# A change to a kernel

A Trainium2 kernel in raw Bass. Each change is traced through the code before it is run; then its result is given, and at the end why.

## The inputs

The reference program's inputs, by name, type and shape:

~~~text
r_dense_t: float32 [512, 256]
ids: int32 [512, 26]
tbl_0: float32 [1000, 64]
tbl_1: float32 [125000, 64]
tbl_2: float32 [1000, 64]
tbl_3: float32 [12500, 64]
tbl_4: float32 [12500, 64]
tbl_5: float32 [12500, 64]
tbl_6: float32 [1000, 64]
tbl_7: float32 [12500, 64]
tbl_8: float32 [1000, 64]
tbl_9: float32 [1250, 64]
tbl_10: float32 [125000, 64]
tbl_11: float32 [1250, 64]
tbl_12: float32 [1250, 64]
tbl_13: float32 [1000, 64]
tbl_14: float32 [1000, 64]
tbl_15: float32 [1250, 64]
tbl_16: float32 [1000, 64]
tbl_17: float32 [1250, 64]
tbl_18: float32 [125000, 64]
tbl_19: float32 [1000, 64]
tbl_20: float32 [1250, 64]
tbl_21: float32 [1000, 64]
tbl_22: float32 [12500, 64]
tbl_23: float32 [1000, 64]
tbl_24: float32 [1000, 64]
tbl_25: float32 [1000, 64]
W_top1: float32 [768, 512]
b_top1: float32 [512]
W_top2: float32 [512, 256]
b_top2: float32 [256]
W_top3: float32 [256, 1]
L0_rec_Wd: float32 [128, 256]
L0_rec_gd: float32 [128]
L0_rec_bd: float32 [128]
L0_rec_Ws: float32 [128, 64]
L0_rec_gs: float32 [128]
L0_rec_bs: float32 [128]
L0_rec_Wsi: float32 [32, 26]
L0_rec_gsi: float32 [32]
L0_rec_bsi: float32 [32]
L0_rec_Wl: float32 [512, 528]
L0_rec_gl: float32 [512]
L0_rec_bl: float32 [512]
~~~

## The kernel

This version passes the check below. Parts that the changes do not touch are left out, as marked.

~~~python
from contextlib import ExitStack
import numpy as np
import concourse.bass as bass
from concourse import mybir
ALU = mybir.AluOpType
ACT = mybir.ActivationFunctionType
AX = mybir.AxisListType
F32 = mybir.dt.float32
I32 = mybir.dt.int32
P = 128
VOCAB = [1000, 125000, 1000, 12500, 12500, 12500, 1000, 12500, 1000, 1250, 125000, 1250, 1250, 1000,
         1000, 1250, 1000, 1250, 125000, 1000, 1250, 1000, 12500, 1000, 1000, 1000]
NF = len(VOCAB)
D = 64
EW = 128
PR = 32
B = 512
CHUNKS = B // P
HALF = P // 2
TILES = HALF * NF // P
QUARTERS = 4
QB = HALF // QUARTERS
SLOTS = CHUNKS * QUARTERS
SPAN = 6
MAXD = 512
USED = 384
DENSE = 256
H1 = 512
# ... lines 29 to 32 left out
KU = USED // P
KD = DENSE // P
EPS = 1e-5
def pair_pieces():
    pieces, at = [], 0
    for band in (0, 1, 3, 2):
        pair, end = BAND * BAND * band, PR * BAND
        while pair < end:
            number = min(end - pair, P - at % P)
# ... lines 42 to 45 left out
PIECES = pair_pieces()
KZ = PIECES[-1][0] + 1
# ... lines 48 to 54 left out
def mix_parts(q):
    parts = []
    for t in range(TILES):
        lo = max(q * QB, first_sample(t))
        hi = min((q + 1) * QB, (P * (t + 1) - 1) // NF + 1)
        if lo < hi:
            parts.append((t, lo - first_sample(t), lo - q * QB, hi - lo))
    return parts
PACK = {}
for _name, _width in (("eye", P), ("ws", EW), ("wsi", PR), ("gs", 1), ("gd", 1), ("bd", 1),
                      ("gl", USED // P), ("bl", USED // P), ("b1", H1 // P), ("b2", H2 // P), ("w3", H2 // P)):
    _at = max([end for _, end in PACK.values()], default=0)
    PACK[_name] = (_at, _at + _width)
PACKED = max(end for _, end in PACK.values())
PAIR_PACK = {}
for _name, _width in (("gsi_p", KZ), ("gsi_c", KZ), ("bsi_p", KZ), ("bsi_c", KZ), ("gsi_m", 1), ("is_p", KZ * MOMENTS),
                      ("is_c", KZ * MOMENTS)):
    _at = max([end for _, end in PAIR_PACK.values()], default=0)
    PAIR_PACK[_name] = (_at, _at + _width)
PAIR_COLUMNS = max(end for _, end in PAIR_PACK.values())
def tower(nc, table, ids, offs, small, row_w, owner, dense_t, wd_t, pairs, wl, w1, w2, z_dram, s_dram, out):
    with ExitStack() as ctx:
        def sb(name, shape, dt=F32):
            return ctx.enter_context(nc.sbuf_tensor(name, shape, dt))
        def psum(name, shape):
            return ctx.enter_context(nc.psum_tensor(name, shape, F32))
        def sem(name):
            return ctx.enter_context(nc.semaphore(name))
        turn_ps = psum("turn_ps", [P, 512])
        quad_ps = psum("quad_ps", [P, 512])
        mix_ps = psum("mix_ps", [P, 512])
        dots_ps = psum("dots_ps", [P, 512])
# ... lines 87 to 94 stand in the diff
        h1_ps = [quad_ps[:], mix_ps[:], proj_ps[:, 0, :], proj_ps[:, 1, :]]
        h2_ps = [o_ps[:], dots_ps[:]]
        h2_last_ps = o_turn_ps
# ... lines 98 to 108 left out
        f_sb = sb("f_sb", [P, 2, 2, 512])
        y_sq = sb("y_sq", [P, 2 * QB, PR])
        var_p = sb("var_p", [P, 2 * QB])
        std_p = sb("std_p", [P, 2 * QB])
        rstd_p = sb("rstd_p", [P, 2 * QB])
        feats = sb("feats", [P, 2, 2 * QB, PR + 2])
        z_mine = sb("z_mine", [P, CHUNKS, PR + 1, PR])
        moments = sb("moments", [MOMENTS, CHUNKS, 4, PR])
        z_pairs = sb("z_pairs", [P, KZ, 4, PR])
        moment_cols = sb("moment_cols", [MOMENTS, P])
        z_last = sb("z_last", [P, KZ, 4, PR])
        moment_last = sb("moment_last", [MOMENTS, P])
        small_sb = sb("small_sb", [P, PACKED])
        eye_sb, ws_sb, wsi_sb, gs_sb, gd_sb, bd_sb, gl_sb, bl_sb, b1_sb, b2_sb, w3_sb = (
# ... lines 123 to 126 left out
        wl_bias = sb("wl_bias", [P, KZ])
        pick_p = sb("pick_p", [P, KZ, MOMENTS])
        pick_c = sb("pick_c", [P, KZ, MOMENTS])
        pick = sb("pick", [P, KZ, MOMENTS])
        one_w = sb("one_w", [P, KZ])
# ... lines 132 to 146 left out
        proj_w = sb("proj_w", [P, EW])
# ... lines 148 to 153 left out
        x_rstd = sb("x_rstd", [P, B])
        x_unit = sb("x_unit", [P, B])
        x_sb = sb("x_sb", [P, B])
# ... lines 157 to 164 stand in the diff
        o_std = sb("o_std", [P, 1])
        o_rstd = sb("o_rstd", [P, 1])
        o_unit = sb("o_unit", [P, USED])
        o_sb = sb("o_sb", [P, KU, B])
        h1_dense = sb("h1_dense", [P, H1 // P, B])
        h1_sb = sb("h1_sb", [P, H1 // P, B])
        h2_sb = sb("h2_sb", [P, H2 // P, B])
        y_out = sb("y_out", [P, CHUNKS])
        ids_in, small_in, mixw_in, dense_in = sem("ids_in"), sem("small_in"), sem("mixw_in"), sem("dense_in")
        w1_in, wl_in, w2_in, out_done = sem("w1_in"), sem("wl_in"), sem("w2_in"), sem("out_done")
        pairs_in, w1_dense_in = sem("pairs_in"), sem("w1_dense_in")
        gathered = [[sem(f"gathered{chunk}_{q}") for q in range(QUARTERS)] for chunk in range(CHUNKS)]
        rows_ready = sem("rows_ready")
        consts = sem("consts")
        prep_dve, prep_pe, prep_act = sem("prep_dve"), sem("prep_pe"), sem("prep_act")
        turned, cols_ready, quad_done, var_ready, std_ready, unit_ready = (
            sem(n) for n in ("turned", "cols_ready", "quad_done", "var_ready", "std_ready", "unit_ready"))
        mixed, f_ready, projected, sq_ready, ssq_ready, stdp_ready = (
            sem(n) for n in ("mixed", "f_ready", "projected", "sq_ready", "ssq_ready", "stdp_ready"))
        y_ready, x_placed, dotted, z_saved, z_moved, z_last_moved = (
            sem(n) for n in ("y_ready", "x_placed", "dotted", "z_saved", "z_moved", "z_last_moved"))
        chain = sem("chain")
        prod_done, rstdn_done, rstdp_done = (sem(n) for n in ("prod_done", "rstdn_done", "rstdp_done"))
        xsum_done, xsum_saved, pick_ready, moment_done, moment_saved, moment_ready = (
            sem(n) for n in ("xsum_done", "xsum_saved", "pick_ready", "moment_done", "moment_saved", "moment_ready"))
        o_done, osq_done, ovar_done, ostd_done, orstd_done, o_scaled, o_turned, o_saved, x_ready, moments_ready = (
# ... lines 191 to 225 stand in the diff
            sp.dma_start(offs_sb[:], offs).then_inc(ids_in, 16)
            sp.dma_start(small_sb[:], small).then_inc(small_in, 16)
            sp.dma_start(wd_sb[:], wd_t).then_inc(dense_in, 16)
            sp.dma_start(dense_sb[:], dense_t).then_inc(dense_in, 16)
            sp.dma_start(w1_sb[:, KU:KU + KD, :], w1[:, KU:KU + KD, :]).then_inc(w1_dense_in, 16)
# ... lines 231 to 234 left out
            sp.dma_start(w1_sb[:, 0:KU, :], w1[:, 0:KU, :]).then_inc(w1_in, 16)
            for q in range(1, QUARTERS):
                sp.wait_ge(gathered[0][q], 32 * tiles_of(q)[1])
                begin, end = (q - 1) * KZ // 3, q * KZ // 3
                sp.dma_start(wl_sb[:, begin:end, :], wl[:, begin:end, :]).then_inc(wl_in, 16)
            sp.dma_start(w2_sb[:], w2).then_inc(w2_in, 16)
            def write_z(chunk):
                sp.wait_ge(z_saved, chunk * QUARTERS + QUARTERS)
                mine = z_mine[:, bass.ds(chunk, 1), :, :]
                sp.dma_start(z_dram[bass.ds(chunk, 1), :, :, :].rearrange("s b p n -> p (s b) n"),
                             mine[:, :, 1:PR + 1, :].rearrange("p s (b c) g -> p (s b) (c g)", b=BANDS)).then_inc(z_out, 16)
                sp.dma_start(s_dram[bass.ds(chunk, 1), :, :].rearrange("s p g -> p (s g)"),
                             mine[:, :, 0, :].rearrange("p s g -> p (s g)")).then_inc(z_out, 16)
                sp.wait_ge(z_out, chunk * 32 + 32)
            def read_z(chunk, pairs_on_rows, semaphore):
                for t, row, band, pair, number in PIECES:
                    sp.dma_start(pairs_on_rows[row:row + number, t, :, :],
                                 z_dram[bass.ds(chunk, 1), band, :, :].rearrange(
                                     "s (k p) (c g) -> (s p c) k g", k=4, g=PR)[pair:pair + number, :, :]
                                 ).then_inc(semaphore, 16)
                sp.dma_start(moments[0:PR, bass.ds(chunk, 1), :, :].rearrange("p s k g -> p (s k) g"),
                             s_dram[bass.ds(chunk, 1), :, :].rearrange("s (k p) g -> p (s k) g", k=4)
# ... lines 257 to 270 left out
        def _(pool):
            pool.memset(ones[:], 1.0).then_inc(consts, 1)
            pool.memset(eps[:], EPS).then_inc(consts, 1)
            pool.memset(gram[:], 0.0).then_inc(consts, 1)
# ... lines 275 to 282 stand in the diff
                            col = (chunk * TILES + t) * 2 + ab
                            pool.indirect_dma_start(
                                out=e_rows[:, chunk, t, D * ab:D * (ab + 1)], out_offset=None, in_=table,
                                in_offset=bass.IndirectOffsetOnAxis(ap=rows_sb[:, col:col + 1], axis=0),
                            ).then_inc(gathered[chunk][q], 16)
        @block.tensor
        def _(pe):
# ... lines 290 to 293 left out
            pe.transpose(turn_ps[:, 0:D], ws_c[:], eye_sb[0:D, 0:D]).then_inc(prep_pe, 1)
            pe.wait_ge(prep_act, 2)
            pe.matmul(mix_ps[:, 0:D], ws_rows[:].rearrange("p a d -> p (a d)"), ws_rows[:, 0, :], start=True,
                      stop=True).then_inc(prep_pe, 1)
            pe.wait_ge(prep_act, 3)
            pe.transpose(dots_ps[0:D, 0:EW], ws_grows[:], eye_sb).then_inc(prep_pe, 1)
            pe.wait_ge(dense_in, 32)
            pe.wait_ge(prep_dve, 3)
            for j in range(KD):
# ... lines 303 to 308 stand in the diff
                mm.then_inc(dense_done, 1)
            pe.wait_ge(w1_dense_in, 16)
# ... lines 311 to 347 stand in the diff
                    mm = pe.matmul(mix_ps[:, PR * at:PR * (at + number)], e_unit[:, t, :],
# ... lines 349 to 365 stand in the diff
                for g in range(2 * QB // 4):
                    for k in range(4):
                        f = feats[:, q % 2, 4 * g + k, :]
# ... lines 369 to 383 stand in the diff
                if is_last(chunk):
                    pairs_on_rows, moments_on_rows, bank = z_last, moment_last, o_last_ps
                    pe.wait_ge(z_last_moved, MOVES)
                    pe.wait_ge(cols_ready, SLOTS)
                else:
                    pairs_on_rows, moments_on_rows, bank = z_pairs, moment_cols, o_ps
                    pe.wait_ge(z_moved, chunk * MOVES + MOVES)
                    wait(pe, o_scaled, chunk)
                for c in part:
                    if c < KZ:
                        pe.matmul(bank[:], pairs_on_rows[:, c, :, :].rearrange("p k g -> p (k g)"), wl_sb[:, c, :],
                                  start=(c == 0), stop=False)
                    else:
                        pe.wait_ge(moments_ready, chunk + 1)
                        pe.matmul(bank[:], moments_on_rows[:], moment_w[:], start=False, stop=True).then_inc(o_done, 1)
# ... lines 399 to 432 stand in the diff
                    for j in range(H2 // P):
                        to = (h2_last_ps[:, P * j:P * (j + 1)] if turn else h2_ps[j][:, P * first:P * (first + number)])
                        mm = pe.matmul(to, w2_sb[:, c, P * j:P * (j + 1)],
                                       h1_sb[:, c, P * first:P * (first + number)],
                                       start=(c == 0 and not (turn and j)),
                                       stop=(c == H1 // P - 1), skip_group_check=True)
                        if c == H1 // P - 1:
                            mm.then_inc(h2_done, 1)
            def top_3(first, number, turn):
                pe.wait_ge(h2_ready, H2 // P * (turn + 1))
                for chunk in range(first, first + number):
                    for c in range(H2 // P):
# ... lines 445 to 458 stand in the diff
        @block.scalar
        def _(act):
            act.wait_ge(consts, 5)
# ... lines 462 to 464 left out
            for half in range(2):
                for ab in range(2):
                    last = act.copy(f_sb[D:P, half, ab, :].rearrange("p (b q) -> p b q", q=PR),
                                    quad_ps[D:P, 0:PR].unsqueeze(1).to_broadcast([P - D, QB, PR]))
            last.then_inc(prep_act, 1)
            act.wait_ge(prep_pe, 2)
            act.copy(ws_rows[:], turn_ps[:, 0:D].unsqueeze(1).to_broadcast([P, 2, D])).then_inc(prep_act, 1)
            act.activation(ws_grows[:], turn_ps[:, 0:D], ACT.Copy, scale=gs_sb[:, 0:1]).then_inc(prep_act, 1)
            act.wait_ge(prep_pe, 3)
            act.copy(gram[0:D, 0:D], mix_ps[0:D, 0:D])
            act.copy(gram[D:P, D:P], mix_ps[D:P, 0:D]).then_inc(prep_act, 1)
            act.wait_ge(prep_pe, 4)
            act.copy(proj_w[D:D + 1, :], ws_sb[D:D + 1, :])
            act.copy(proj_w[0:D, :], dots_ps[0:D, 0:EW]).then_inc(prep_act, 1)
            act.wait_ge(prep_pe, 5)
# ... lines 480 to 517 stand in the diff
                for ab in range(2):
# ... lines 519 to 526 stand in the diff
                         dots_ps[:, 0:(PR + 1) * n].rearrange("p (g c) -> p c g", c=PR + 1)).then_inc(z_saved, 1)
            def save_xsum():
                act.wait_ge(xsum_done, 1)
                act.copy(moments[PR:PR + 1, :, :, :].rearrange("p s k g -> p (s k g)"),
                         xsum_ps[PR:PR + 1, :]).then_inc(xsum_saved, 1)
            def save_moment_w():
                act.wait_ge(moment_done, 1)
                act.activation(moment_w[:], moment_ps, ACT.Copy, scale=gsi_m[0:MOMENTS, :]).then_inc(moment_saved, 1)
            def gain_wl(first, number):
                act.wait_ge(wl_mean_ready, 1)
                act.wait_ge(moment_done, 1)
# ... lines 538 to 548 stand in the diff
                else:
                    act.wait_ge(z_moved, chunk * MOVES + MOVES)
                    wait(act, o_done, chunk)
                act.copy((moment_last if is_last(chunk) else moment_cols)[:],
                         moments[:, bass.ds(chunk, 1), :, :].rearrange("p s k g -> p (s k g)")
                         ).then_inc(moments_ready, 1)
            def square_o(chunk):
                act.wait_ge(o_done, chunk + 1)
                act.activation(o_sq[:], (o_last_ps if is_last(chunk) else o_ps)[:], ACT.Square).then_inc(osq_done, 1)
            def root_o(chunk):
                act.wait_ge(ovar_done, chunk + 1)
                act.activation(o_std[:], o_var[:], ACT.Sqrt, bias=eps[:, 0:1], scale=1.0 / MAXD).then_inc(ostd_done, 1)
            def scale_o(chunk):
                act.wait_ge(orstd_done, chunk + 1)
# ... lines 563 to 592 stand in the diff
            save_o(CHUNKS - 1)
            relu_1(CHUNKS - 1, 1, 1)
# ... lines 595 to 597 left out
            act.copy(y_out[:], y_ps).then_inc(y_done, 1)
        @block.vector
        def _(dve):
# ... lines 601 to 605 left out
            def centre(out, in_, mean, width):
                link(dve.tensor_reduce(mean, in_, AX.X, ALU.add))
                link(dve.tensor_scalar(mean, mean, 1.0 / width, None, ALU.mult))
                return dve.tensor_tensor(out, in_, mean.unsqueeze(2).to_broadcast(list(in_.shape)), ALU.subtract)
            dve.wait_ge(ids_in, 32)
            dve.tensor_tensor(rows_sb[:], ids_sb[:], offs_sb[:], ALU.add).then_inc(rows_ready, 1)
# ... lines 612 to 621 left out
            dve.tensor_tensor(mixw_sb[:], row_w_sb[:].unsqueeze(2).to_broadcast(wide),
                              owner_sb[:].unsqueeze(3).to_broadcast(wide), ALU.mult).then_inc(prep_dve, 1)
            dve.wait_ge(prep_act, 7)
# ... lines 625 to 641 stand in the diff
                dve.tensor_tensor(e_prod[:, 0:2 * nt, :].rearrange("p a d -> p (a d)"), quad_ps[:, 0:P * nt],
# ... lines 643 to 650 stand in the diff
                dve.wait_ge(rstdp_done, s + 1)
                wait(dve, dotted, s - 1)
                for ab in range(2):
                    dve.tensor_tensor(feats[:, q % 2, QB * ab:QB * (ab + 1), 2:PR + 2],
# ... lines 655 to 663 stand in the diff
                wait(dve, mixed, s - QUARTERS + 1 + (q < QUARTERS - 1))
                dve.tensor_tensor(e_unit[:, t0:t0 + nt, :].rearrange("p t (a d) -> p (t a) d", d=D),
# ... lines 666 to 674 stand in the diff
                                  ALU.add).then_inc(wl_summed, 1)
                if first + number == KZ:
                    dve.wait_ge(wl_summed, 2)
                    link(dve.tensor_scalar(wl_mean[:], wl_mean[:], -1.0 / MAXD, None, ALU.mult))
                    dve.tensor_tensor(wl_bias[:], wl_mean[:], wl_gain[:], ALU.mult).then_inc(wl_mean_ready, 1)
            def choose_moments():
                dve.wait_ge(pairs_in, 16)
                shape = [P, KZ, MOMENTS]
                link(dve.tensor_tensor(pick_p[:], is_p.rearrange("p (k m) -> p k m", m=MOMENTS),
                                       bsi_c.unsqueeze(2).to_broadcast(shape), ALU.mult))
                link(dve.tensor_tensor(pick_c[:], is_c.rearrange("p (k m) -> p k m", m=MOMENTS),
                                       bsi_p.unsqueeze(2).to_broadcast(shape), ALU.mult))
                link(dve.tensor_tensor(pick[:], pick_p[:], pick_c[:], ALU.add))
                link(dve.tensor_tensor(one_w[:], bsi_p, bsi_c, ALU.mult))
                dve.tensor_scalar(pick[:, :, MOMENTS - 1], one_w[:], float(EW), None, ALU.mult).then_inc(pick_ready, 1)
                link(dve.tensor_tensor(wl_gain[:], gsi_p, gsi_c, ALU.mult))
            def centre_moment_w():
                dve.wait_ge(moment_saved, 1)
                link(dve.tensor_reduce(moment_mean[:], moment_w[:], AX.X, ALU.add))
                link(dve.tensor_scalar(moment_mean[:], moment_mean[:], 1.0 / MAXD, None, ALU.mult))
                dve.tensor_scalar(moment_w[:], moment_w[:], moment_mean[:, 0:1], None,
                                  ALU.subtract).then_inc(moment_ready, 1)
            def variance_o(chunk):
                dve.wait_ge(osq_done, chunk + 1)
                dve.tensor_reduce(o_var[:], o_sq[:], AX.X, ALU.add).then_inc(ovar_done, 1)
# ... lines 700 to 720 stand in the diff
    from concourse.bass_utils import run_bass_kernel_spmd
    a = {k: np.asarray(v) for k, v in inputs.items()}
# ... lines 723 to 726 left out
    order = np.arange(B).reshape(CHUNKS, 2, QUARTERS, QB // 4, 4).transpose(0, 4, 2, 1, 3).reshape(-1)
# ... lines 728 to 737 left out
    put("gl", columns(a["L0_rec_gl"][:USED]))
    put("bl", columns(a["L0_rec_bl"][:USED]))
# ... lines 740 to 748 left out
    first = np.array([first_sample(t) for t in range(TILES)])[:, None]
    owner = ((sample - first)[:, :, None] == np.arange(SPAN)).astype(np.float32).transpose(1, 0, 2)
    p_of, c_of = np.zeros((P, KZ), int), np.zeros((P, KZ), int)
    for t, row, band, pair, number in PIECES:
# ... lines 753 to 793 left out
~~~

## The check

Each version is built for the chip and then run in the instruction-level simulator with its race detector on. The run must end, and the outputs must be finite and agree with the reference within bounds. A version can fail by a data race, a semaphore race, a deadlock, NaN or inf, wrong values, a read of memory that it has not written, or a refusal by the build. The simulator fills memory that was never written with NaN and refuses most reads of bytes that still belong to an earlier tile.

## Change 1, to the kernel above

~~~diff
--- before.py
+++ after.py
@@ -87,8 +87,7 @@
         proj_ps = psum("proj_ps", [P, 2, 512])
         o_ps = psum("o_ps", [P, 512])
         o_turn_ps = psum("o_turn_ps", [P, 512])
-        dense_ps = [o_ps[:], o_turn_ps[:], dots_ps[:], mix_ps[:]]
-        bl_ps = o_turn_ps
+        dense_ps = [o_ps[:], o_turn_ps[:], o_ps[:], o_turn_ps[:]]
         xsum_ps = proj_ps[:, 1, :]
         moment_ps = o_ps[0:MOMENTS, :]
         o_last_ps = turn_ps
@@ -157,8 +156,6 @@
         wl_sb = sb("wl_sb", [P, KZ, MAXD])
         wl_mean = sb("wl_mean", [P, KZ])
         w1_sb = sb("w1_sb", [P, KU + KD, H1])
-        w1_g = sb("w1_g", [P, KU, H1])
-        b1_all = sb("b1_all", [P, H1 // P])
         w2_sb = sb("w2_sb", [P, H1 // P, H2])
         o_sq = sb("o_sq", [P, MAXD])
         o_var = sb("o_var", [P, 1])
@@ -191,35 +188,18 @@
             sem(n) for n in ("o_done", "osq_done", "ovar_done", "ostd_done", "orstd_done", "o_scaled", "o_turned",
                              "o_saved", "x_ready", "moments_ready"))
         wl_summed, z_out = sem("wl_summed"), sem("z_out")
-        bl_done, b1_ready, dense_done, dense_saved, wl_mean_ready, wl_ready, w1_ready, h1_summed = (
-            sem(n) for n in ("bl_done", "b1_ready", "dense_done", "dense_saved", "wl_mean_ready", "wl_ready",
-                             "w1_ready", "h1_summed"))
+        dense_done, dense_saved, wl_mean_ready, wl_ready, h1_summed, o_saved_dve = (
+            sem(n) for n in ("dense_done", "dense_saved", "wl_mean_ready", "wl_ready", "h1_summed", "o_saved_dve"))
         h1_done, h1_ready, h2_done, h2_ready, top_done, y_done = (
             sem(n) for n in ("h1_done", "h1_ready", "h2_done", "h2_ready", "top_done", "y_done"))
         block = ctx.enter_context(nc.Block())
-        def slots(stages, extra=()):
-            latest = max(late for late, _ in stages)
-            def slot(chunk, q, s):
-                for late, stage in stages:
-                    if 0 <= s - late < SLOTS:
-                        stage(chunk + (q - late) // QUARTERS, (q - late) % QUARTERS)
-                for after, work in extra:
-                    if s == after:
-                        work()
-            for s in range(SLOTS + latest):
-                slot(s // QUARTERS, s % QUARTERS, s)
+        def place(s):
+            return s // QUARTERS, s % QUARTERS
         def wait(eng, semaphore, count):
             if not isinstance(count, int) or count > 0:
                 eng.wait_ge(semaphore, count)
-        def with_last(stage):
-            def of_chunk(chunk, q):
-                if q == QUARTERS - 1:
-                    stage(chunk)
-            return of_chunk
         def is_last(chunk):
             return isinstance(chunk, int) and chunk == CHUNKS - 1
-        def in_loop(stage):
-            return with_last(lambda chunk: stage(chunk) if chunk < CHUNKS - 2 else None)
         @block.sync
         def _(sp):
             sp.dma_start(ids_sb[:], ids).then_inc(ids_in, 16)
@@ -275,8 +255,14 @@
             pool.memset(proj_w[:], 0.0).then_inc(consts, 1)
             pool.memset(feats[:, :, :, 0], 1.0).then_inc(consts, 1)
             pool.wait_ge(rows_ready, 1)
+            def after_round(i):
+                if i >= 1:
+                    pool.wait_ge(dotted, i)
+                elif i == 0:
+                    pool.wait_ge(mixed, 1)
             for chunk in range(CHUNKS):
                 for q in range(QUARTERS):
+                    after_round(chunk * QUARTERS + q - 2)
                     t0, nt = tiles_of(q)
                     for t in range(t0, t0 + nt):
                         for ab in range(2):
@@ -303,6 +289,8 @@
                 mm = pe.matmul(proj_ps[:, 0, :], wd_c[:, j, :], dense_sb[:, j, :], start=(j == 0), stop=(j == KD - 1))
             mm.then_inc(prep_pe, 1)
             def top_dense(j):
+                if j >= 2:
+                    pe.wait_ge(dense_saved, j - 1)
                 for c in range(KD):
                     mm = pe.matmul(dense_ps[j], w1_sb[:, KU + c, P * j:P * (j + 1)], dense_sb[:, c, :],
                                    start=(c == 0), stop=(c == KD - 1))
@@ -311,37 +299,27 @@
             top_dense(0)
             pe.wait_ge(prep_act, 6)
             pe.matmul(proj_ps[:, 1, :], ones[:], x_sq[:], start=True, stop=True).then_inc(prep_pe, 1)
-            for j in range(1, H1 // P):
-                top_dense(j)
             def sum_x():
                 pe.wait_ge(x_ready, 1)
                 pe.matmul(xsum_ps, ones[:], x_sb[:], start=True, stop=True).then_inc(xsum_done, 1)
-                pe.wait_ge(dense_saved, H1 // P)
-            def top_bl():
-                pe.wait_ge(w1_in, 16)
-                for j in range(H1 // P):
-                    for c in range(KU):
-                        mm = pe.matmul(bl_ps[:, j:j + 1], w1_sb[:, c, P * j:P * (j + 1)], bl_sb[:, c:c + 1],
-                                       start=(c == 0), stop=(c == KU - 1))
-                mm.then_inc(bl_done, 1)
-                pe.wait_ge(xsum_saved, 1)
             def weigh_moments(first, number):
                 pe.wait_ge(wl_in, 16 * 3)
                 pe.wait_ge(pick_ready, 1)
+                pe.wait_ge(dense_saved, H1 // P)
                 for c in range(first, first + number):
                     mm = pe.matmul(moment_ps, pick[:, c, :], wl_sb[:, c, :], start=(c == 0), stop=(c == KZ - 1))
                 if first + number == KZ:
                     mm.then_inc(moment_done, 1)
-            def turn(chunk, q):
+            def turn(s):
+                chunk, q = place(s)
                 t0, nt = tiles_of(q)
-                s = chunk * QUARTERS + q
                 pe.wait_ge(gathered[chunk][q], 32 * nt)
                 wait(pe, cols_ready, s)
                 for t in range(nt):
                     mm = pe.transpose(turn_ps[:, P * t:P * (t + 1)], e_rows[:, chunk, t0 + t, :], eye_sb)
                 mm.then_inc(turned, 1)
-            def mix(chunk, q):
-                s = chunk * QUARTERS + q
+            def mix(s):
+                _, q = place(s)
                 pe.wait_ge(unit_ready, s + 1)
                 wait(pe, f_ready, 2 * s)
                 for n, (t, lo, at, number) in enumerate(mix_parts(q)):
@@ -349,17 +327,17 @@
                                    mixw_sb[:, t, lo:lo + number, :].rearrange("k b p -> k (b p)"),
                                    start=(n == 0), stop=(n == len(mix_parts(q)) - 1), skip_group_check=True)
                 mm.then_inc(mixed, 1)
-            def quad(chunk, q):
+            def quad(s):
+                _, q = place(s)
                 _, nt = tiles_of(q)
-                s = chunk * QUARTERS + q
                 pe.wait_ge(cols_ready, s + 1)
                 wait(pe, var_ready, s)
                 for t in range(nt):
                     mm = pe.matmul(quad_ps[:, P * t:P * (t + 1)], e_cols[:, q % 2, P * t:P * (t + 1)], gram[:],
                                    start=True, stop=True)
                 mm.then_inc(quad_done, 1)
-            def dots(chunk, q):
-                s = chunk * QUARTERS + q
+            def dots(s):
+                _, q = place(s)
                 pe.wait_ge(y_ready, 2 * s + 2)
                 pe.wait_ge(x_placed, s + 1)
                 wait(pe, z_saved, s)
@@ -369,15 +347,12 @@
                         mm = pe.matmul(dots_ps[PR * k:PR * (k + 1), (PR + 1) * g:(PR + 1) * (g + 1)], f[:, 2:PR + 2],
                                        f[:, 0:PR + 1], start=True, stop=True)
                 mm.then_inc(dotted, 1)
-            def project(chunk, q):
-                s = chunk * QUARTERS + q
-                for ab in range(2):
-                    wait(pe, y_ready, 2 * s - 1 + ab)
-                    pe.wait_ge(f_ready, 2 * s + ab + 1)
-                    pe.matmul(proj_ps[:, ab, :], proj_w[:], f_sb[:, q % 2, ab, :], start=True,
-                              stop=True).then_inc(projected, 1)
-                if isinstance(s, int) and s == SLOTS - 2:
-                    top_1_early()
+            def project(s, ab):
+                _, q = place(s)
+                wait(pe, y_ready, 2 * s - 1 + ab)
+                pe.wait_ge(f_ready, 2 * s + ab + 1)
+                pe.matmul(proj_ps[:, ab, :], proj_w[:], f_sb[:, q % 2, ab, :], start=True,
+                          stop=True).then_inc(projected, 1)
             def linear(chunk, part=range(KZ + 1)):
                 pe.wait_ge(wl_ready, KZ)
                 pe.wait_ge(moment_ready, 1)
@@ -399,34 +374,66 @@
             def turn_o(chunk):
                 pe.wait_ge(o_scaled, chunk + 1)
                 wait(pe, o_saved, chunk)
+                wait(pe, o_saved_dve, chunk)
                 for j in range(KU):
                     mm = pe.transpose(o_turn_ps[:, P * j:P * (j + 1)], o_unit[:, P * j:P * (j + 1)], eye_sb)
                 mm.then_inc(o_turned, 1)
             def top_1(j, first, number):
                 for c in range(KU):
-                    mm = pe.matmul(h1_ps[j][:, P * first:P * (first + number)], w1_g[:, c, P * j:P * (j + 1)],
+                    mm = pe.matmul(h1_ps[j][:, P * first:P * (first + number)], w1_sb[:, c, P * j:P * (j + 1)],
                                    o_sb[:, c, P * first:P * (first + number)], start=(c == 0), stop=(c == KU - 1))
                 return mm
-            def top_1_early():
-                pe.wait_ge(w1_ready, 1)
-                pe.wait_ge(o_saved, CHUNKS - 2)
-                pe.wait_ge(var_ready, SLOTS)
-                top_1(0, 0, CHUNKS - 2)
-            slots([(3, project), (1, quad), (0, turn), (2, mix), (4, dots), (8, in_loop(turn_o)), (7, in_loop(linear))],
-                  extra=[(1, sum_x), (1, top_bl), (3, lambda: weigh_moments(0, 3)),
-                         (4, lambda: weigh_moments(3, KZ - 3)), (SLOTS + 2, lambda: linear(CHUNKS - 2, range(0, 3)))])
-            pe.wait_ge(w1_ready, 1)
-            pe.wait_ge(w2_in, 16)
+            def rows_round(i):
+                turn(i)
+                if i >= 1:
+                    project(i - 1, 0)
+                quad(i)
+                if i >= 1:
+                    project(i - 1, 1)
+            for i in range(SLOTS - 1):
+                if i == 1:
+                    pe.wait_ge(xsum_saved, 1)
+                rows_round(i)
+                mix(i)
+                if i == 0:
+                    sum_x()
+                if i < 3:
+                    top_dense(i + 1)
+                if i == 3:
+                    weigh_moments(0, 3)
+                if i == 4:
+                    weigh_moments(3, KZ - 3)
+                if i in (6, 10):
+                    linear(i // 4 - 1, range(0, 3))
+                if i in (7, 11):
+                    linear(i // 4 - 1, range(3, KZ + 1))
+                if i in (8, 12):
+                    turn_o(i // 4 - 2)
+                if i == SLOTS - 2:
+                    linear(CHUNKS - 2, range(0, 4))
+                if i >= 1:
+                    dots(i - 1)
+            last = SLOTS - 1
+            rows_round(last)
+            linear(CHUNKS - 2, range(4, KZ + 1))
+            mix(last)
+            dots(last - 1)
+            project(last, 0)
+            project(last, 1)
+            pe.wait_ge(w1_in, 16)
             pe.wait_ge(o_saved, CHUNKS - 2)
-            linear(CHUNKS - 2, range(3, KZ + 1))
-            for j in range(1, H1 // P - 1):
-                top_1(j, 0, CHUNKS - 2)
+            pe.wait_ge(o_saved_dve, CHUNKS - 2)
+            pe.wait_ge(var_ready, SLOTS)
+            top_1(0, 0, CHUNKS - 2)
             turn_o(CHUNKS - 2)
-            top_1(H1 // P - 1, 0, CHUNKS - 2)
+            top_1(1, 0, CHUNKS - 2)
+            dots(last)
             pe.wait_ge(o_saved, CHUNKS - 1)
-            for j in range(H1 // P):
+            pe.wait_ge(o_saved_dve, CHUNKS - 1)
+            for j in range(2):
                 top_1(j, CHUNKS - 2, 1).then_inc(h1_done, 1)
-            linear(CHUNKS - 1)
+            for j in range(2, H1 // P):
+                top_1(j, 0, CHUNKS - 1).then_inc(h1_done, 1)
             def top_2(first, number, turn, part=range(H1 // P)):
                 for c in part:
                     pe.wait_ge(h1_ready, H1 // P * turn + c + 1)
@@ -445,14 +452,17 @@
                         mm = pe.matmul(y_ps[:, chunk:chunk + 1], h2_sb[:, c, P * chunk:P * (chunk + 1)], w3_sb[:, c:c + 1],
                                        start=(c == 0), stop=(c == H2 // P - 1))
                 return mm
+            pe.wait_ge(w2_in, 16)
             pe.wait_ge(z_saved, SLOTS)
             top_2(0, CHUNKS - 1, 0, range(0, 2))
+            linear(CHUNKS - 1)
+            top_2(0, CHUNKS - 1, 0, range(2, 3))
             turn_o(CHUNKS - 1)
-            top_2(0, CHUNKS - 1, 0, range(2, 3))
+            top_2(0, CHUNKS - 1, 0, range(3, 4))
             pe.wait_ge(o_saved, CHUNKS)
+            pe.wait_ge(o_saved_dve, CHUNKS)
             for j in range(H1 // P):
                 top_1(j, CHUNKS - 1, 1).then_inc(h1_done, 1)
-            top_2(0, CHUNKS - 1, 0, range(3, 4))
             top_2(CHUNKS - 1, 1, 1)
             top_3(0, CHUNKS - 1, 0)
             top_3(CHUNKS - 1, 1, 1).then_inc(top_done, 1)
@@ -480,38 +490,35 @@
             act.activation(x_sq[:], proj_ps[:, 0, :], ACT.Square).then_inc(prep_act, 1)
             act.wait_ge(prep_pe, 6)
             act.activation(x_std[:], proj_ps[:, 1, :], ACT.Sqrt, bias=eps[:, 0:1], scale=1.0 / EW).then_inc(prep_act, 1)
-            for j in range(H1 // P):
+            def save_dense(j):
                 act.wait_ge(dense_done, j + 1)
                 act.copy(h1_dense[:, j, :], dense_ps[j]).then_inc(dense_saved, 1)
-            def square(chunk, q):
-                s = chunk * QUARTERS + q
-                wait(act, ssq_ready, s)
-                for ab in range(2):
-                    act.wait_ge(projected, 2 * s + ab + 1)
-                    act.activation(y_sq[:, QB * ab:QB * (ab + 1), :].rearrange("p b q -> p (b q)"),
-                                   proj_ps[:, ab, :], ACT.Square).then_inc(sq_ready, 1)
-            def save_cols(chunk, q):
+            save_dense(0)
+            def square(s, ab):
+                wait(act, ssq_ready, 2 * (s - 1) + ab + 1)
+                act.wait_ge(projected, 2 * s + ab + 1)
+                act.activation(y_sq[:, QB * ab:QB * (ab + 1), :].rearrange("p b q -> p (b q)"),
+                               proj_ps[:, ab, :], ACT.Square).then_inc(sq_ready, 1)
+            def save_cols(s):
+                _, q = place(s)
                 _, nt = tiles_of(q)
-                s = chunk * QUARTERS + q
                 act.wait_ge(turned, s + 1)
                 wait(act, quad_done, s - 1)
                 act.copy(e_cols[:, q % 2, 0:P * nt], turn_ps[:, 0:P * nt]).then_inc(cols_ready, 1)
-            def save_f(chunk, q):
-                s = chunk * QUARTERS + q
+            def save_f(s):
+                _, q = place(s)
                 act.wait_ge(mixed, s + 1)
                 wait(act, projected, 2 * s - 2)
                 for ab in range(2):
                     act.copy(f_sb[0:D, q % 2, ab, :], mix_ps[D * ab:D * (ab + 1), :]).then_inc(f_ready, 1)
-            def root_n(chunk, q):
-                s = chunk * QUARTERS + q
+            def root_n(s):
                 act.wait_ge(var_ready, s + 1)
                 act.activation(std_n[:], var_n[:], ACT.Sqrt, bias=eps[:, 0:1], scale=1.0 / EW).then_inc(std_ready, 1)
-            def root_p(chunk, q):
-                s = chunk * QUARTERS + q
-                act.wait_ge(ssq_ready, s + 1)
+            def root_p(s):
+                act.wait_ge(ssq_ready, 2 * s + 2)
                 act.activation(std_p[:], var_p[:], ACT.Sqrt, bias=eps[:, 0:1], scale=1.0 / PR).then_inc(stdp_ready, 1)
-            def place_x(chunk, q):
-                s = chunk * QUARTERS + q
+            def place_x(s):
+                chunk, q = place(s)
                 act.wait_ge(x_ready, 1)
                 wait(act, dotted, s - 1)
                 x = x_sb[:].rearrange("p (s k q a i) -> p s k q a i", s=CHUNKS, k=4, q=QUARTERS, a=2)
@@ -519,8 +526,8 @@
                     src = x[:, bass.ds(chunk, 1), :, q, ab, :].rearrange("p s k i -> p (s i) k")
                     last = act.copy(feats[:, q % 2, QB * ab:QB * (ab + 1), 1].rearrange("p (i k) -> p i k", k=4), src)
                 last.then_inc(x_placed, 1)
-            def save_z(chunk, q):
-                s = chunk * QUARTERS + q
+            def save_z(s):
+                chunk, q = place(s)
                 act.wait_ge(dotted, s + 1)
                 n = 2 * QB // 4
                 act.copy(z_mine[:, bass.ds(chunk, 1), :, n * q:n * (q + 1)].rearrange("p s c g -> p (s c) g"),
@@ -538,11 +545,6 @@
                 for c in range(first, first + number):
                     act.activation(wl_sb[:, c, :], wl_sb[:, c, :], ACT.Identity, bias=wl_bias[:, c:c + 1],
                                    scale=wl_gain[:, c:c + 1]).then_inc(wl_ready, 1)
-            def gain_w1():
-                act.wait_ge(w1_in, 16)
-                for c in range(KU):
-                    last = act.activation(w1_g[:, c, :], w1_sb[:, c, :], ACT.Copy, scale=gl_sb[:, c:c + 1])
-                last.then_inc(w1_ready, 1)
             def take_moments(chunk):
                 if is_last(chunk):
                     act.wait_ge(z_last_moved, MOVES)
@@ -563,30 +565,71 @@
                 act.activation(o_unit[:], (o_last_ps if is_last(chunk) else o_ps)[:, 0:USED], ACT.Copy, scale=o_rstd[:, 0:1]).then_inc(o_scaled, 1)
             def save_o(chunk):
                 act.wait_ge(o_turned, chunk + 1)
-                act.copy(o_sb[:, :, :].rearrange("p j (s b) -> p j s b", b=P)[:, :, bass.ds(chunk, 1), :],
-                         o_turn_ps[:, 0:USED].rearrange("p (j s b) -> p j s b", s=1, b=P)).then_inc(o_saved, 1)
-            slots([(8, in_loop(square_o)), (2, root_n), (3, square), (3, root_p), (8, in_loop(root_o)),
-                        (8, in_loop(scale_o)), (0, save_cols), (3, place_x), (2, save_f), (4, save_z), (8, in_loop(save_o)),
-                        (6, with_last(lambda chunk: None if is_last(chunk) else take_moments(chunk)))],
-                  extra=[(1, save_xsum), (2, gain_w1), (5, save_moment_w), (5, lambda: gain_wl(0, 1)),
-                         (6, lambda: gain_wl(1, 2)), (7, lambda: gain_wl(3, KZ - 3))])
+                for j in range(2):
+                    last_copy = act.activation(o_sb[:, j, P * chunk:P * (chunk + 1)], o_turn_ps[:, P * j:P * (j + 1)],
+                                               ACT.Identity, bias=bl_sb[:, j:j + 1], scale=gl_sb[:, j:j + 1])
+                last_copy.then_inc(o_saved, 1)
+            for i in range(SLOTS - 1):
+                save_cols(i)
+                if i >= 1:
+                    square(i - 1, 0)
+                root_n(i)
+                if i >= 1:
+                    square(i - 1, 1)
+                    place_x(i - 1)
+                    root_p(i - 1)
+                if i in (8, 12):
+                    square_o(i // 4 - 2)
+                    root_o(i // 4 - 2)
+                save_f(i)
+                if i in (8, 12):
+                    scale_o(i // 4 - 2)
+                if i == 0:
+                    save_xsum()
+                if i < 3:
+                    save_dense(i + 1)
+                if i == 4:
+                    save_moment_w()
+                    gain_wl(0, 1)
+                if i == 5:
+                    gain_wl(1, KZ - 1)
+                if i in (6, 10, 14):
+                    take_moments((i - 6) // 4)
+                if i in (8, 12):
+                    save_o(i // 4 - 2)
+                if i >= 1:
+                    save_z(i - 1)
+            last = SLOTS - 1
+            save_cols(last)
+            square(last - 1, 0)
+            root_n(last)
+            square(last - 1, 1)
+            place_x(last - 1)
+            root_p(last - 1)
+            save_f(last)
+            square_o(CHUNKS - 2)
+            save_z(last - 1)
+            place_x(last)
+            square(last, 0)
+            square(last, 1)
+            root_o(CHUNKS - 2)
+            scale_o(CHUNKS - 2)
+            root_p(last)
+            save_o(CHUNKS - 2)
+            save_z(last)
             def relu_1(first, number, turn):
                 for j in range(H1 // P):
                     act.wait_ge(h1_summed, H1 // P * turn + j + 1)
                     at = slice(P * first, P * (first + number))
                     act.activation(h1_sb[:, j, at], h1_dense[:, j, at], ACT.Relu,
-                                   bias=b1_all[:, j:j + 1]).then_inc(h1_ready, 1)
+                                   bias=b1_sb[:, j:j + 1]).then_inc(h1_ready, 1)
             def relu_2(first, number, turn):
                 for j in range(H2 // P):
                     act.wait_ge(h2_done, H2 // P * 2 if turn else j + 1)
                     at = slice(P * first, P * (first + number))
                     act.activation(h2_sb[:, j, at], h2_last_ps[:, P * j:P * (j + 1)] if turn else h2_ps[j][:, at], ACT.Relu, bias=b2_sb[:, j:j + 1]).then_inc(h2_ready, 1)
-            square_o(CHUNKS - 2)
-            root_o(CHUNKS - 2)
-            scale_o(CHUNKS - 2)
-            save_o(CHUNKS - 2)
+            relu_1(0, CHUNKS - 1, 0)
             take_moments(CHUNKS - 1)
-            relu_1(0, CHUNKS - 1, 0)
             square_o(CHUNKS - 1)
             root_o(CHUNKS - 1)
             scale_o(CHUNKS - 1)
@@ -625,17 +668,14 @@
             link(dve.reciprocal(x_rstd[:], x_std[:]))
             link(dve.tensor_tensor(x_unit[:], proj_ps[:, 0, :], x_rstd[:], ALU.mult))
             dve.tensor_scalar(x_sb[:], x_unit[:], gd_sb[:, 0:1], bd_sb[:, 0:1], ALU.mult, ALU.add).then_inc(x_ready, 1)
-            def variance_p(chunk, q):
-                s = chunk * QUARTERS + q
+            def variance_p(s, ab):
                 wait(dve, stdp_ready, s)
-                for ab in range(2):
-                    dve.wait_ge(sq_ready, 2 * s + ab + 1)
-                    last = dve.tensor_reduce(var_p[:, QB * ab:QB * (ab + 1)], y_sq[:, QB * ab:QB * (ab + 1), :], AX.X,
-                                             ALU.add)
-                last.then_inc(ssq_ready, 1)
-            def variance_n(chunk, q):
+                dve.wait_ge(sq_ready, 2 * s + ab + 1)
+                dve.tensor_reduce(var_p[:, QB * ab:QB * (ab + 1)], y_sq[:, QB * ab:QB * (ab + 1), :], AX.X,
+                                  ALU.add).then_inc(ssq_ready, 1)
+            def variance_n(s):
+                chunk, q = place(s)
                 t0, nt = tiles_of(q)
-                s = chunk * QUARTERS + q
                 dve.wait_ge(quad_done, s + 1)
                 wait(dve, std_ready, s)
                 dve.wait_ge(gathered[chunk][q], 32 * nt)
@@ -643,8 +683,8 @@
                                   e_rows[:, chunk, t0:t0 + nt, :].rearrange("p t d -> p (t d)"), ALU.mult).then_inc(prod_done, 1)
                 dve.wait_ge(prod_done, s + 1)
                 dve.tensor_reduce(var_n[:, 0:2 * nt], e_prod[:, 0:2 * nt, :], AX.X, ALU.add).then_inc(var_ready, 1)
-            def norm_p(chunk, q):
-                s = chunk * QUARTERS + q
+            def norm_p(s):
+                _, q = place(s)
                 wide = [P, QB, PR]
                 dve.wait_ge(stdp_ready, s + 1)
                 dve.reciprocal(rstd_p[:], std_p[:]).then_inc(rstdp_done, 1)
@@ -655,9 +695,9 @@
                                       proj_ps[:, ab, :].rearrange("p (b q) -> p b q", q=PR),
                                       rstd_p[:, QB * ab:QB * (ab + 1)].unsqueeze(2).to_broadcast(wide),
                                       ALU.mult).then_inc(y_ready, 1)
-            def norm_n(chunk, q):
+            def norm_n(s):
+                chunk, q = place(s)
                 t0, nt = tiles_of(q)
-                s = chunk * QUARTERS + q
                 dve.wait_ge(std_ready, s + 1)
                 dve.reciprocal(rstd_n[:], std_n[:]).then_inc(rstdn_done, 1)
                 dve.wait_ge(rstdn_done, s + 1)
@@ -666,9 +706,6 @@
                                   e_rows[:, chunk, t0:t0 + nt, :].rearrange("p t (a d) -> p (t a) d", d=D),
                                   rstd_n[:, 0:2 * nt].unsqueeze(2).to_broadcast([P, 2 * nt, D]),
                                   ALU.mult).then_inc(unit_ready, 1)
-            def sum_b1():
-                dve.wait_ge(bl_done, 1)
-                dve.tensor_tensor(b1_all[:], bl_ps[:, 0:H1 // P], b1_sb, ALU.add).then_inc(b1_ready, 1)
             def mean_wl(first, number):
                 dve.wait_ge(wl_in, 16 * 3)
                 dve.tensor_reduce(wl_mean[:, first:first + number], wl_sb[:, first:first + number, :], AX.X,
@@ -700,21 +737,53 @@
             def invert_o(chunk):
                 dve.wait_ge(ostd_done, chunk + 1)
                 dve.reciprocal(o_rstd[:], o_std[:]).then_inc(orstd_done, 1)
-            slots([(2, norm_n), (8, in_loop(variance_o)), (3, variance_p), (8, in_loop(invert_o)), (3, norm_p),
-                        (1, variance_n)],
-                  extra=[(1, choose_moments), (1, sum_b1), (3, lambda: mean_wl(0, 3)), (4, lambda: mean_wl(3, KZ - 3)),
-                         (5, centre_moment_w)])
+            def save_o(chunk):
+                j = KU - 1
+                dve.wait_ge(o_turned, chunk + 1)
+                dve.tensor_scalar(o_sb[:, j, P * chunk:P * (chunk + 1)], o_turn_ps[:, P * j:P * (j + 1)],
+                                  gl_sb[:, j:j + 1], bl_sb[:, j:j + 1], ALU.mult, ALU.add).then_inc(o_saved_dve, 1)
+            for i in range(SLOTS - 1):
+                variance_n(i)
+                if i >= 1:
+                    variance_p(i - 1, 0)
+                norm_n(i)
+                if i >= 1:
+                    variance_p(i - 1, 1)
+                    norm_p(i - 1)
+                if i in (8, 12):
+                    variance_o(i // 4 - 2)
+                    invert_o(i // 4 - 2)
+                    save_o(i // 4 - 2)
+                if i == 1:
+                    choose_moments()
+                if i == 2:
+                    mean_wl(0, 3)
+                if i == 3:
+                    mean_wl(3, KZ - 3)
+                if i == 4:
+                    centre_moment_w()
+            last = SLOTS - 1
+            variance_n(last)
+            variance_p(last - 1, 0)
+            norm_n(last)
+            variance_p(last - 1, 1)
+            norm_p(last - 1)
+            variance_o(CHUNKS - 2)
+            variance_p(last, 0)
+            variance_p(last, 1)
+            invert_o(CHUNKS - 2)
+            norm_p(last)
+            save_o(CHUNKS - 2)
             def add_dense(first, number, turn):
                 for j in range(H1 // P):
                     dve.wait_ge(h1_done, H1 // P * turn + j + 1)
                     at = slice(P * first, P * (first + number))
                     dve.tensor_tensor(h1_dense[:, j, at], h1_ps[j][:, at], h1_dense[:, j, at],
                                       ALU.add).then_inc(h1_summed, 1)
-            variance_o(CHUNKS - 2)
-            invert_o(CHUNKS - 2)
             add_dense(0, CHUNKS - 1, 0)
             variance_o(CHUNKS - 1)
             invert_o(CHUNKS - 1)
+            save_o(CHUNKS - 1)
             add_dense(CHUNKS - 1, 1, 1)
 def kernel(**inputs):
     import concourse.bacc as bacc
~~~

### Trace

1. The hunks in order.
- `dense_ps` becomes `o_ps, o_turn_ps, o_ps, o_turn_ps`; `bl_ps` goes.
- `w1_g` and `b1_all` go.
- `bl_done`, `b1_ready`, `w1_ready` go, `o_saved_dve` comes; `place(s)` replaces `slots`.
- Pool: gathers of slot s wait on `mixed` or `dotted`.
- `top_dense(j)` waits `dense_saved >= j-1` for j >= 2.
- PE: `top_bl` goes, the `dense_saved` wait moves into `weigh_moments`, `turn` and `mix` take `s`.
- `quad`, `dots` take `s`.
- `project(s, ab)` is split by half of `proj_ps`.
- `turn_o` waits `o_saved_dve`; `top_1` reads `w1_sb`; rounds and tail are written out.
- PE tail: `linear(3)` and `top_2` are reordered.
- ACT: `save_dense(j)`, `square(s, ab)`, new `ssq_ready` counts.
- `save_z` takes `s`.
- `gain_w1` goes.
- ACT `save_o` reads blocks 0 and 1 of `o_turn_ps` with gain and bias; rounds are written out; `relu_1` takes `b1_sb`.
- DVE `variance_p(s, ab)` increments `ssq_ready` per half.
- `norm_p`, `norm_n` take `s`; `sum_b1` goes.
- New DVE `save_o` reads block 2 of `o_turn_ps`; rounds are written out.

2. Constants: CHUNKS = 4, SLOTS = 16, KU = 3, H1 // P = 4. Each `[P, 512]` fp32 PSUM tensor is 2 KiB per partition, one bank. SBUF use shrinks.

3. Can the pool waits close a cycle? Slot 2 waits `mixed >= 1`, given by `mix(0)` in PE round 0. Slot 3 waits `dotted >= 1`, given by `dots(0)` in round 1. Slot 15 waits `dotted >= 13`, given by `dots(12)` in round 13. All precede the `turn(s)` that needs the gather. `wl_in` reaches 48 only after `gathered[0][3]`, hence after `dots(0)`. That needs `norm_p(0)` in DVE round 1, ahead of `mean_wl(0, 3)` in round 2. The chain is free of cycles.

4. Is a reused dense bank overwritten early? `top_dense(2)` writes `o_ps` after `dense_saved >= 1`, the copy out of `o_ps`. `top_dense(3)` writes `o_turn_ps` after `dense_saved >= 2`. `moment_ps` lies in `o_ps`, and `weigh_moments` waits `dense_saved >= 4`, which `save_dense(3)` gives in ACT round 2. `linear(0)` overwrites `o_ps` after `moment_ready`, which follows `moment_saved`. Each reuse has its wait.

5. Waits lost with `top_bl` and `gain_w1`. `xsum_saved >= 1` returns before round 1, ahead of `project(0, 1)` into `proj_ps[:, 1, :]`. `w1_in >= 16` returns before the first `top_1`. `sum_x` waits `x_ready`, which follows the reads of both halves of `proj_ps` through `x_std` and `x_unit`. `gl_sb`, `bl_sb`, `b1_sb` come from `small_sb`, which ACT already reads at `ws_sb[D:D + 1, :]` in the preamble, and DVE at `gd_sb`.

6. `ssq_ready` now counts two per slot. `square(0, 0)` computes -1 and `square(0, 1)` computes 0, both skipped. `square(1, 0)` waits 1, the reduce of half 0 of slot 0; `square(15, 1)` waits 30, the reduce of half 1 of slot 14. `root_p(s)` waits 2s+2, both halves. `variance_p` waits `stdp_ready >= s` before rewriting `var_p`. `norm_p` reads `proj_ps` on DVE after `stdp_ready >= s+1`, after both ACT squares. `project(s, ab)` waits `y_ready >= 2s-1+ab`, DVE's read of that half in slot s-1. The counts agree.

7. A middle round, i = 5. `turn(5)` needs `cols_ready >= 5` from ACT round 4. `project(4, 0)` needs `y_ready >= 7` and `f_ready >= 9`, both from round 4. Then come `quad(5)`, `variance_n(5)`, `root_n(5)`, `norm_n(5)`, `mix(5)`. `dots(4)` needs `y_ready >= 10`, `x_placed >= 5` and `z_saved >= 4`, which `norm_p(4)`, `place_x(4)` and `save_z(3)` supply without PE moving past `dots(4)`. The round completes.

8. Chunk 0 of the linear stage. `linear(0, range(0, 3))` in round 6 needs `wl_ready >= KZ` from ACT round 5 and `z_moved`, which rests on `save_z(3)` in round 4. The SP lines that call `read_z` are left out. `take_moments(0)` in ACT round 6 lets round 7 finish with `o_done` = 1. In round 8 ACT runs `square_o`, `root_o`, `save_f(8)`, `scale_o`; DVE runs `variance_o`, `invert_o` after `norm_n(8)`, which `mix(8)` needs. PE then runs `turn_o(0)` and `o_turned` becomes 1.

9. Who reads `o_turn_ps` after that increment? ACT: `act.wait_ge(o_turned, chunk + 1)`, then two activations of `o_turn_ps[:, P * j:P * (j + 1)]`, columns 0 to 255, all 128 partitions. DVE: `dve.wait_ge(o_turned, chunk + 1)`, then `tensor_scalar` from columns 256 to 383, all 128 partitions. Both ranges lie in the one bank and cover the same four quadrants.

10. Does any line order the two readers? DVE's earlier waits are `osq_done` and `ostd_done`, which ACT increments before its `save_o`. ACT's earlier wait is `orstd_done`, which DVE increments before its `save_o`. ACT never waits `o_saved_dve` and DVE never waits `o_saved`; only PE waits both. Timing joins them as well: DVE has nothing between `invert_o(0)` and `save_o(0)`, and in round 8 ACT has nothing between `scale_o(0)` and `save_o(0)`, so both stand at the same wait and one increment releases them. The Trainium skill, "PSUM — Partial Sum Buffer", states that two different engines on one bank and quadrant collide, a ScalarE read with a VectorE read included, even at disjoint columns, and that guarding goes by bank and quadrant. This is an unordered bank conflict. It repeats in round 12 and for chunks 2 and 3.

11. The PE tail. `top_1(0, ...)` writes `quad_ps` after `var_ready >= 16`. `top_1(1, ...)` writes `mix_ps` after `project(15, 1)` waited `f_ready >= 32`. `top_1(2)` and `top_1(3)` write `proj_ps` after `dots(15)` waited `y_ready >= 32`. The chunk 2 groups start in banks whose earlier groups have ended, and `start` clears bits only. `top_2` writes `o_ps` after `turn_o(2)` waited `o_scaled >= 3`, and `dots_ps` after `z_saved >= 16`. The chunk 3 `top_1` follows `h1_ready >= 4`, so `add_dense` has read all four banks. `h2_last_ps` is written after `o_saved >= 4` and `o_saved_dve >= 4`.

12. Tail order on ACT. `relu_1(0, 3, 0)` precedes `take_moments(3)`. It needs `h1_done >= 4`, which PE gives before `linear(3)` waits `moments_ready >= 4`, so neither blocks the other.

13. Values and operands. After the transpose a feature lies on a partition, so `gl * o + bl` per partition followed by `w1_sb` equals the earlier folded weights and bias. `ACT.Identity` with pointer scale and bias, and a `tensor_scalar` with one PSUM input, two fp32 pointer scalars and an SBUF output, are legal operands.

14. Weighing. The printed lines give no deadlock, no wrong count and no unwritten read before round 8. The first fault is the pair of `save_o(0)` reads, ACT and DVE on the bank of `o_turn_ps`, unordered on every schedule and released together by `o_turned` = 1. The remaining doubt is whether the detector reports two reads as a conflict; if it does not, the other steps point to a pass. The forecast is a failure by PSUM bank conflict.

Verdict before the run: it fails with a data race (chance of passing: 17 in 100).

### Result

The version failed with a data race.

~~~text
PsumBankConflict: PSUM bank conflict (core 0): Activation READ(o_turn_ps) and the earlier DVE READ(o_turn_ps) both use PSUM bank 7, partitions 0-31, and nothing orders them: the earlier instruction is DVE instruction #111 and engine Activation is only synchronized with DVE instructions through #110.
Prior Instruction I-2291 : DVE TensorScalarPtr wait:S[o_turned]>=1 out=[dt.float32@o_sb_set+1024:[[1536, 128], [1, 128]]] in=[dt.float32@o_turn_ps_set+256:[[512, 128], [1, 128]], dt.float32@small_sb_set+293:[[305, 128], [1, 1]], dt.float32@small_sb_set+296:[[305, 128], [1, 1]]] op0=AluOpType.mult reverse0=False op1=AluOpType.add reverse1=False apply_transpose=False is_tensor_scalar_addr=False is_scalar_tensor_tensor=False is_tensor_tensor_scan=False negate_second_output=False  update:S[o_saved_dve]++1
Current Instruction I-1797 : ACT Activation wait:S[o_turned]>=1 out=[dt.float32@o_sb_set:[[1536, 128], [1, 128]]] in=[dt.float32@o_turn_ps_set:[[512, 128], [1, 128]], dt.float32@small_sb_set+294:[[305, 128], [1, 1]], dt.float32@small_sb_set+291:[[305, 128], [1, 1]], 0] func=ActivationFunctionType.Identity 
~~~

## Trying a fix

Steps 9 and 10 found this: DVE `tensor_scalar` (I-2291, DVE instruction #111) and ACT `activation` (I-1797) both read `o_turn_ps`, PSUM bank 7, after `o_turned>=1`, with ACT synchronized only through #110. DVE needs ACT's completion, `o_saved`, before its read.

~~~diff
--- before.py
+++ after.py
@@ -740,5 +740,5 @@
             def save_o(chunk):
                 j = KU - 1
-                dve.wait_ge(o_turned, chunk + 1)
+                dve.wait_ge(o_saved, chunk + 1)
                 dve.tensor_scalar(o_sb[:, j, P * chunk:P * (chunk + 1)], o_turn_ps[:, P * j:P * (j + 1)],
                                   gl_sb[:, j:j + 1], bl_sb[:, j:j + 1], ALU.mult, ALU.add).then_inc(o_saved_dve, 1)
~~~

`o_saved` rises on the second ACT read, which itself follows `o_turned`, so the DVE read comes after both ACT reads and the transposes in every chunk. ACT reaches its `save_o` needing only `invert_o` and, for chunk 2, `variance_p(15, 1)`, both ahead of the DVE wait, so no cycle appears. PE still waits on both before rewriting the bank. Left-out lines and a later conflict that this stop hid remain the risk; a pass is likely. Chance of passing: 84 in 100.

The patched version passed the check.

The run confirms that the added order clears the conflict and leaves no deadlock; the patched version was not run on a chip. The patch cures the fault, keeps the split and gives up the overlap of the two evacuations. An ACT wait on `o_saved_dve` would also order them. "needing only `invert_o`" is false: `save_f(8)` also needs `norm_n(8)`, and `relu_1` needs `add_dense`; both precede the DVE wait.

## Why change 1 failed

The rule stands in the Trainium skill, "PSUM — Partial Sum Buffer": two engines on one bank and quadrant at the same time collide, read against read and at disjoint columns included. Before the change ACT alone copied all `USED` columns of each transposed chunk, so no second engine read the bank beside it. A chip would be harmed where the reads overlap, with `PSUM_COLLISION` and wrong data (not run).

The trace in hindsight. Steps 9 and 10 decided it, and they hold. The doubt of step 14 is settled: the detector reports two unordered reads of one bank by different engines as a conflict. Step 8 rested on left-out SP lines for `z_moved` and said so. Step 5 rested on left-out lines for the waits on `small_in` and did not mark that. The trace named no second fault, and none showed after the patch. The patched version keeps the pool waits, the reused dense banks and the `ssq_ready` counts of steps 3, 4 and 6, which the simulator accepted; that settles nothing about the chip.

To carry over. When a change splits the evacuation of a PSUM tensor between ScalarE and VectorE, check that the two parts lie in different banks or quadrants, or that one engine waits on the other; disjoint columns behind one shared producer semaphore can still collide.
